# A change to a kernel

A Trainium2 kernel in raw Bass. Each change is traced through the code before it is run; then its result is given, and at the end why.

## The inputs

From the reference program:

~~~python
kernel_name = 'mk_cond_resid_d2_seqx_r4_f5b6bb'
~~~

The reference program's inputs, by name, type and shape:

~~~text
x: float32 [16, 256, 256]
cond_1024: float32 [16, 256]
L0_cond_Wx: float32 [256, 1024]
L0_cond_Wh: float32 [256, 1024]
L0_cond_b: float32 [1024]
L1_cond_base_up: float32 [256, 256]
L1_cond_base_down: float32 [256, 256]
L1_cond_ln_gamma: float32 [256]
L1_cond_ln_beta: float32 [256]
L1_cond_W1: float32 [256, 256]
L1_cond_bias1: float32 [256]
L1_cond_W2: float32 [256, 8192]
L1_cond_bias2: float32 [8192]
~~~

## The kernel

This version passes the check below. Parts that the changes do not touch are left out, as marked.

~~~python
from contextlib import ExitStack
import concourse.bass as bass
from concourse import mybir
F32 = mybir.dt.float32
ALU = mybir.AluOpType
ACT = mybir.ActivationFunctionType
AX = mybir.AxisListType
B, T, D, H = 16, 256, 256, 256
G = 4
P = 128
NQ, NM, C = 4, 2, 32
TB = 8
NBLK = T // TB
RANK = 8
GC = 3 * C
# ... lines 16 to 30 stand in the diff
    with ctx:
        def sb(name, shape):
            return ctx.enter_context(nc.sbuf_tensor(name, shape, F32))
        def psum(name):
            return ctx.enter_context(nc.psum_tensor(name, [P, 512], F32))
        def sem(name):
            return ctx.enter_context(nc.semaphore(name))
        ident = sb("ident", [P, P])
        zeros = sb("zeros", [P, P])
        ones = sb("ones", [P, P])
        gelu_0 = sb("gelu_0", [1, 1])
# ... lines 42 to 50 stand in the diff
        down_raw = sb("down_raw", [P, NM, D])
        down = sb("down", [P, NM, D])
        up_raw = sb("up_raw", [P, NM, D])
        up_t = sb("up_t", [P, 2, D])
        a1_t = sb("a1_t", [P, D])
        b2_t = sb("b2_t", [P, D])
        b1_w = sb("b1_w", [P, 2, P])
        a2_w = sb("a2_w", [P, NM, P])
        c_in = sb("c_in", [B, D])
        c_gamma = sb("c_gamma", [B, D])
        c_beta = sb("c_beta", [B, D])
        c_mid = sb("c_mid", [B, D])
        c_sq = sb("c_sq", [B, D])
        c_norm = sb("c_norm", [B, D])
        c_stat = sb("c_stat", [B, 5])
        c_t = sb("c_t", [P, 2, B])
        w1 = sb("w1", [P, 2, D])
        b1_col = sb("b1_col", [P, 2])
        hid_win = sb("hid_win", [P, 2, 3 * B])
        w2_tiles = [sb(f"w2_{n}", [P, 2, D * RANK]) for n in range(3)]
        w2 = {q: w2_tiles[n % 3] for n, q in enumerate(QUARTERS)}
# ... lines 72 to 85 stand in the diff
        tanc = [sb(f"tanc{m}", [P, C]) for m in range(NM)]
        hid = [sb(f"hid{m}", [P, C]) for m in range(NM)]
# ... lines 88 to 95 left out
        y_nat = [[sb(f"y_nat{lane}_{i}", [P, D]) for i in range(2)] for lane in lanes]
        z_bank = [psum(f"z{m}") for m in range(NM)]
        o_bank = psum("z_o")
        aux = psum("aux")
        out_bank = psum("out_bank")
        x_bank = [psum(f"x_bank{i}") for i in range(2)]
        mid_bank, up_bank = (aux, x_bank[0]), (out_bank, x_bank[1])
# ... lines 103 to 115 stand in the diff
        up_psum, up_ready = sem("up_psum"), sem("up_ready")
# ... lines 117 to 125 stand in the diff
        seeded = [sem(f"seeded{m}") for m in both]
        seeded_o, zo_ready, gate_o_ready = sem("seeded_o"), sem("zo_ready"), sem("gate_o_ready")
        z_ready = [sem(f"z_ready{m}") for m in both]
        gates_ready = [sem(f"gates_ready{m}") for m in both]
        prod_ready = [sem(f"prod_ready{m}") for m in both]
        cell_ready = [sem(f"cell_ready{m}") for m in both]
        tanc_ready = [sem(f"tanc_ready{m}") for m in both]
        hid_ready = [sem(f"hid_ready{m}") for m in both]
        ht_ready = [sem(f"ht_ready{m}") for m in both]
        xp_ready = sem("xp_ready")
        u_psum, u_ready = ([sem(f"{n}{i}") for i in lanes] for n in ("u_psum", "u_ready"))
        mid_psum, act_ready = ([sem(f"{n}{i}") for i in lanes] for n in ("mid_psum", "act_ready"))
        v_psum, v_ready = ([sem(f"{n}{i}") for i in lanes] for n in ("v_psum", "v_ready"))
        out_psum, y_ready = ([sem(f"{n}{i}") for i in lanes] for n in ("out_psum", "y_ready"))
# ... lines 140 to 157 stand in the diff
                self.par, self.turn, self.p = self.k % 2, self.k // 2, par
            def plus(self, n):
                return Blk(0, 0, self.k + n)
            def at_least(self, n):
                return self.k >= n
            def exists(self):
                return 0 <= self.k < NBLK
        def schedule(one_block):
            for pair in range(NBLK // 2):
                for par in range(2):
                    one_block(Blk(pair, par), pair < NBLK // 2 - 1)
        class Job:
            def __init__(self, blk, lane):
                self.blk, self.lane = blk, lane
                self.seq = blk.plus(-EARLY) if lane == 0 else blk
                self.xp = xp[blk.par] if lane == 0 else xp_early[blk.k]
        def follower(k):
            return Job(k.plus(-1), 0) if k.at_least(EARLY + 1) else None
        def early(k):
            n = k.k - (NBLK - 2)
            return Job(Blk(0, 0, n), 1) if 0 <= n < EARLY else None
        end = Blk(NBLK // 2, 0)
        last, last_early = follower(end), early(end)
        @block.sync
        def _(sp):
# ... lines 183 to 199 stand in the diff
                first = a.blk.k * TB
# ... lines 201 to 231 stand in the diff
                if not k.at_least(1):
                    load_w2(QUARTERS[1])
                if front:
                    load_seed(k.plus(2))
                if not k.at_least(1):
                    load_w2(QUARTERS[2])
                if not k.at_least(2) and k.k == 1:
                    sp.wait_ge(w_psum, 1)
                    load_w2(QUARTERS[3])
                done = follower(k.plus(-1))
                if done and done.seq.exists():
# ... lines 243 to 246 left out
            store_y(follower(Blk(NBLK // 2 - 1, 1)))
            store_y(last_early)
            store_y(last)
            for lane, jobs in enumerate((NBLK - EARLY, EARLY)):
                for i in range(2):
                    sp.wait_ge(stored[lane][i], 16 * ((jobs + 1 - i) // 2))
        @block.scalar
        def _(act):
            act.wait_ge(zeroed, 2)
# ... lines 256 to 267 stand in the diff
            def seed_o(buf, s):
                act.activation(o_bank[:, 0:OC], seed[buf][:, s, NM * GC:ZW], ACT.Copy).then_inc(seeded_o, 1)
            def gelu_mid(a):
                act.wait_ge(mid_psum[a.lane], a.seq.k + 1)
                if a.seq.at_least(1):
                    act.wait_ge(out_psum[a.lane], a.seq.k)
                act.activation(act_t[a.lane][:, :, :],
                               mid_bank[a.lane][:, 0:2 * P].rearrange("p (l t) -> p l t", l=2),
                               ACT.Gelu).then_inc(act_ready[a.lane], 1)
            def copy_y(a):
# ... lines 278 to 286 stand in the diff
                    act.wait_ge(hidden_psum, 1)
                    for i in range(2):
                        act.activation(hid_win[:, i, B:2 * B], aux[:, i * B:(i + 1) * B], ACT.Gelu,
                                       bias=b1_col[:, i:i + 1]).then_inc(hidden_ready, 1)
                if k == 0 and s in (4, 5):
                    act.wait_ge(up_psum, s - 3)
                    act.activation(up_t[:, s - 4, :], out_bank[:, 0:D], ACT.Copy).then_inc(up_ready, 1)
                if k >= 1 and ((k - 1) * TB + s) % W_STEPS == W_STEPS - 1:
                    n = ((k - 1) * TB + s) // W_STEPS
                    q = QUARTERS[n]
# ... lines 297 to 309 stand in the diff
                if k == 2 and s in (2, 6):
                    n = s // 4
# ... lines 312 to 330 stand in the diff
                seed_bank(0, 0, m)
            seed_o(0, 0)
            def one_block(k, front):
                a, e, done = follower(k), early(k), follower(k.plus(-1))
                for s in range(TB):
                    n = k.k * TB + (s + 1)
                    more = s < TB - 1 or front or k.p == 0
                    ahead, s_next = (k, s + 1) if s < TB - 1 else (k.plus(1), 0)
# ... lines 339 to 348 stand in the diff
                                       scale=0.5).then_inc(tanc_ready[m], 1)
                    gates_of(0)
                    gates_of(1)
# ... lines 352 to 355 left out
                    if more:
                        act.wait_ge(gates_ready[0], n)
                        seed_bank(ahead.par, s_next, 0)
                    tanh_cell(1)
                    if more:
                        act.wait_ge(gates_ready[1], n)
# ... lines 362 to 364 left out
                    if s == TB - 2 and (front or k.p == 0):
                        ahead = k.plus(1)
                        act.wait_ge(seed_loaded[ahead.par], (ahead.turn + 1) * (16 * NQ))
# ... lines 368 to 379 left out
                    if s == (6 if a else 7) and k.plus(3).exists():
                        evacuate_x(k.plus(3))
            schedule(one_block)
            copy_y(follower(Blk(NBLK // 2 - 1, 1)))
# ... lines 384 to 386 left out
            copy_y(last)
        @block.tensor
# ... lines 389 to 416 stand in the diff
                    pe.wait_ge(v_ready[0], a.seq.k)
                pe.wait_ge(wt_ready, 2)
                pe.wait_ge(xp_ready, a.blk.k * 2 + 2)
                for m in both:
                    ins = pe.matmul(mid_bank[a.lane][:, 0:P], a2_w[:, m, :], a.xp[:, m, :],
                                    start=(m == 0), stop=(m == 1))
                ins.then_inc(u_psum[a.lane], 1)
            def down_full(a, parts):
                for i in parts:
                    l, part = divmod(i, 3)
                    if i == 0:
                        pe.wait_ge(w_copied, 4)
                        pe.wait_ge(down_ready, 1)
                        pe.wait_ge(u_ready[a.lane], a.seq.k + 1)
                    cols = slice(l * P, (l + 1) * P)
                    lhs, rhs = ((down[:, part, cols], a.xp[:, part, :]) if part < 2 else
                                (b2_t[:, cols], u_own[a.lane][:, :]))
                    ins = pe.matmul(mid_bank[a.lane][:, cols], lhs, rhs, start=(part == 0), stop=(part == 2))
                    if i == 5:
                        ins.then_inc(mid_psum[a.lane], 1)
            def up_rank(a):
                pe.wait_ge(act_ready[a.lane], a.seq.k + 1)
                for l in range(2):
                    ins = pe.matmul(mid_bank[a.lane][:, 0:P], b1_w[:, l, :], act_t[a.lane][:, l, :],
                                    start=(l == 0), stop=(l == 1))
                ins.then_inc(v_psum[a.lane], 1)
            def up_full(a, parts):
                for i in parts:
                    m, part = divmod(i, 3)
                    if i == 0:
                        if a.seq.at_least(1):
                            pe.wait_ge(y_copied[a.lane], a.seq.k)
                        pe.wait_ge(up_ready, 2)
                        pe.wait_ge(v_ready[a.lane], a.seq.k + 1)
                    cols = slice(m * P, (m + 1) * P)
                    lhs, rhs = ((up_t[:, part, cols], act_t[a.lane][:, part, :]) if part < 2 else
                                (a1_t[:, cols], v_own[a.lane][:, :]))
                    ins = pe.matmul(up_bank[a.lane][:, cols], lhs, rhs, start=(part == 0), stop=(part == 2))
                    if i == 5:
                        ins.then_inc(out_psum[a.lane], 1)
            def transpose_y(a, halves):
                if 0 in halves:
                    pe.wait_ge(y_ready[a.lane], a.seq.k + 1)
                for m in halves:
                    ins = pe.transpose(up_bank[a.lane][:, m * P:(m + 1) * P], y_t[a.lane][:, m, :], ident[:, :])
                if 1 in halves:
                    ins.then_inc(yt_psum[a.lane], 1)
            def make_weights(k, s):
                if k == 0 and s == 2:
                    pe.wait_ge(ln_step, 7)
                    pe.wait_ge(xt_ready, 3)
                    for i in range(2):
                        ins = pe.transpose(aux[:, i * B:(i + 1) * B], c_norm[:, i * P:(i + 1) * P], ident[0:B, 0:B])
                    ins.then_inc(cond_t_psum, 1)
                if k == 0 and s == 3:
                    pe.wait_ge(w_loaded["w1"], 32)
                    pe.wait_ge(cond_t_ready, 1)
                    for i in range(2):
                        for kc in range(2):
                            ins = pe.matmul(aux[:, i * B:(i + 1) * B], w1[:, kc, i * P:(i + 1) * P], c_t[:, kc, :],
                                            start=(kc == 0), stop=(kc == 1))
                    ins.then_inc(hidden_psum, 1)
                if k == 0 and s in (4, 5):
                    if s == 4:
                        pe.wait_ge(w_loaded["up"], 32)
                    else:
                        pe.wait_ge(up_ready, 1)
                    for m in both:
                        ins = pe.transpose(out_bank[:, m * P:(m + 1) * P], up_raw[:, m, (s - 4) * P:(s - 3) * P],
                                           ident[:, :])
                    ins.then_inc(up_psum, 1)
                if k >= 1:
                    n, i = divmod((k - 1) * TB + s, W_STEPS)
                    q, odd, part = QUARTERS[n], i // 3, i % 3
                    if n == 0 and i == 0:
                        pe.wait_ge(w_loaded["b2row"], 16)
# ... lines 493 to 499 left out
                    for j in range(NQ):
# ... lines 501 to 503 left out
                        else:
                            lhs = hid_win[:, part - 1, window]
                            rhs = w2[q][:, part - 1, :].rearrange("p (d r) -> p r d", r=RANK)[:, r, :]
                        ins = pe.matmul(out_bank[32 * j:32 * (j + 1), 0:D], lhs, rhs, start=(i == 0),
                                        stop=(i == W_STEPS - 1))
                    if i == W_STEPS - 1:
                        ins.then_inc(w_psum, 1)
                if k == 2 and s in (2, 6):
                    n = s // 4
                    pe.wait_ge(w_copied, n + 1)
                    if n == 0:
                        pe.wait_ge(xt_ready, k + 3)
                    else:
                        pe.wait_ge(wt_ready, 1)
                    for i in range(2):
                        ins = pe.transpose(aux[:, i * P:(i + 1) * P], w_tmp[:, n, i * P:(i + 1) * P], ident[:, :])
                    ins.then_inc(wt_psum, 1)
            pe.wait_ge(zeroed, 2)
            for i in range(WARM_UP):
                ins = pe.matmul((*z_bank, o_bank)[i % 3][:, 0:GC], zeros[:, :], zeros[:, 0:GC], start=True, stop=True)
            ins.then_inc(bits_set, 1)
            pe.wait_ge(consts_made, 6)
# ... lines 526 to 538 stand in the diff
                pieces = PIECES[2 if a else 1 if k.at_least(1) else 0]
                for s in range(TB):
                    n = k.k * TB + (s + 1)
                    if s > 0:
                        h_prev = h_t[k.par][:, :, s - 1, 0:B]
                    elif k.at_least(1):
# ... lines 545 to 562 stand in the diff
                    if s == 0 and done and done.seq.exists():
                        transpose_y(done, (1,))
                    if s == 7 and not front and k.p == 1:
                        pe.wait_ge(v_ready[1], last_early.seq.k)
                        down_rank(last_early)
                    if s in x_steps and k.plus(3).exists():
                        if not k.at_least(1):
                            pe.wait_ge(hidden_ready, 2)
                        if k.at_least(EARLY - 1) and not k.at_least(EARLY):
                            pe.wait_ge(wt_ready, 2)
                        if a and s == x_steps[0]:
                            pe.wait_ge(v_ready[0], a.seq.k + 1)
                        transpose_x(k.plus(3), [m for m in both if x_steps[m] == s])
                    if a:
                        if s == 0:
                            if front:
                                pe.wait_ge(xt_ready, f.k + 1)
# ... lines 580 to 588 left out
                    if e:
                        if s == 0:
                            pe.wait_ge(xz_ready, NBLK * XQ)
# ... lines 592 to 598 left out
                        if s == 7:
                            transpose_y(e, both)
                    if front:
                        if not k.at_least(1):
# ... lines 603 to 611 stand in the diff
            schedule(one_block)
            transpose_y(follower(Blk(NBLK // 2 - 1, 1)), (1,))
# ... lines 614 to 623 left out
            transpose_y(last_early, both)
            transpose_y(last, both)
        @block.vector
        def _(dve):
            def evacuate_projection(f, q):
# ... lines 629 to 636 stand in the diff
                                  own_row[:, :].unsqueeze(2).to_broadcast([P, B, TB]), ALU.mult).then_inc(done, 1)
            def mask_u(a):
                dve.wait_ge(u_psum[a.lane], a.seq.k + 1)
                mask(mid_bank[a.lane], u_own[a.lane], u_ready[a.lane])
            def mask_v(a):
                dve.wait_ge(v_psum[a.lane], a.seq.k + 1)
                mask(mid_bank[a.lane], v_own[a.lane], v_ready[a.lane])
            def add_residual(a):
                dve.wait_ge(out_psum[a.lane], a.seq.k + 1)
# ... lines 646 to 684 stand in the diff
            dve.wait_ge(ln_step, 2)
            dve.tensor_scalar(c_mid[:, :], c_in[:, :], c_stat[:, 1:2], None, ALU.add).then_inc(ln_step, 1)
            dve.wait_ge(ln_step, 3)
            dve.tensor_tensor(c_sq[:, :], c_mid[:, :], c_mid[:, :], ALU.mult).then_inc(ln_step, 1)
            dve.wait_ge(ln_step, 4)
            dve.reduce_sum(c_stat[:, 2:3], c_sq[:, :], AX.X).then_inc(ln_step, 1)
# ... lines 691 to 697 stand in the diff
                now = gates[s % 2][m]
                dve.wait_ge(gates_ready[m], n)
                dve.scalar_tensor_tensor(prod[m][:, :], now[:, 0:2 * C], 1.0, now[:, 2 * C:4 * C],
                                         ALU.add, ALU.mult).then_inc(prod_ready[m], 1)
            def new_cell(s, m, n):
                dve.wait_ge(prod_ready[m], n)
                dve.scalar_tensor_tensor(gates[(s + 1) % 2][m][:, GC:GC + C], prod[m][:, C:2 * C], 0.5,
                                         prod[m][:, 0:C], ALU.mult, ALU.add).then_inc(cell_ready[m], 1)
            def new_hidden(s, m, n):
                dve.wait_ge(tanc_ready[m], n)
                dve.scalar_tensor_tensor(hid[m][:, :], gate_o[:, C * m:C * (m + 1)], 1.0, tanc[m][:, :],
                                         ALU.add, ALU.mult).then_inc(hid_ready[m], 1)
            def transpose_hidden(k, s, m, n):
                dve.wait_ge(hid_ready[m], n)
                dve.transpose(h_t[k.par][:, m, s, :], hid[m][:, :]).then_inc(ht_ready[m], 1)
# ... lines 713 to 718 stand in the diff
                    dve.wait_ge(ln_pow, 2)
                    dve.tensor_tensor(c_norm[:, :], c_sq[:, :], c_beta[:, :], ALU.add).then_inc(ln_step, 1)
                if k == 0 and s == 2:
                    dve.wait_ge(cond_t_psum, 1)
                    dve.tensor_copy(c_t[:, :, :], aux[:, 0:2 * B].rearrange("p (k b) -> p k b", k=2))\
                       .then_inc(cond_t_ready, 1)
                if k == 1 and s == 0:
                    dve.wait_ge(w_loaded["down"], 16 * NM)
                    dve.tensor_scalar(down[:, :, :], down_raw[:, :, :], 0.5, None, ALU.mult).then_inc(down_ready, 1)
            def one_block(k, front):
                a, e, f = follower(k), early(k), k.plus(2)
                for s in range(TB):
                    n = k.k * TB + (s + 1)
# ... lines 732 to 739 stand in the diff
                    if s == 7 and not front and k.p == 1:
                        mask_u(last_early)
# ... lines 742 to 751 left out
                    if s == 6 and a:
                        add_residual(a)
# ... lines 754 to 762 stand in the diff
                        make_weights(k.k, s)
            schedule(one_block)
# ... lines 765 to 770 left out
        def _(pool):
            pool.memset(ident[:, :], 0.0).then_inc(consts_made, 1)
            pool.wait_ge(consts_made, 1)
            pool.affine_select(out=ident[:, :], in_=ident[:, :], compare_op=ALU.not_equal, fill=1.0, base=0,
                               pattern=[[-1, P]], channel_multiplier=1).then_inc(consts_made, 1)
            pool.memset(neg_half[:, :], -0.5).then_inc(consts_made, 1)
            pool.memset(one_win[:, :], 0.0).then_inc(consts_made, 1)
# ... lines 778 to 798 stand in the diff
                for m in both:
# ... lines 800 to 822 stand in the diff
def kernel(**inputs):
    import numpy as _np
# ... lines 825 to 837 left out
~~~

## The check

Each version is built for the chip and then run in the instruction-level simulator with its race detector on. The run must end, and the outputs must be finite and agree with the reference within bounds. A version can fail by a data race, a semaphore race, a deadlock, NaN or inf, wrong values, a read of memory that it has not written, or a refusal by the build. The simulator fills memory that was never written with NaN and refuses most reads of bytes that still belong to an earlier tile.

## Change 1, to the kernel above

~~~diff
--- before.py
+++ after.py
@@ -16,15 +16,16 @@
 OC = NM * C
 ZW = NM * GC + OC
 OG = NM
-Z_EARLY = 52
 XQ = NQ
 XW = G * H // XQ
 LN_EPS = 1e-5
 QUARTERS = (1, 2, 0, 3)
 W_STEPS = 6
 EARLY = 3
-N_PIECES = 16
-PIECES = ((0, 0, 0, 4, 4, 7, 10, 14, 16), (0, 2, 4, 6, 8, 10, 12, 14, 16), (0, 2, 6, 7, 8, 10, 11, 12, 16))
+N_PIECES = 8
+PIECES = ((0, 0, 0, 2, 2, 4, 5, 7, 8), (0, 1, 2, 3, 4, 5, 6, 7, 8), (0, 1, 3, 4, 5, 6, 6, 6, 8))
+EVACUATE_AT = (1, 3, 5, 7)
+N_X = 4
 WARM_UP = 4
 def lstm_adapter(nc, x, cond, Wx, Wh, b, base_up, base_down, gamma, beta, W1, bias1, W2, bias2, out):
     ctx = ExitStack()
@@ -42,9 +43,7 @@
         one_win = sb("one_win", [1, 3 * B])
         own_row = sb("own_row", [P, B])
         neg_half = sb("neg_half", [B, 1])
-        wx_raw = sb("wx_raw", [P, NM, G * H])
-        wh_raw = sb("wh_raw", [P, NM, G * H])
-        b_raw = sb("b_raw", [P, G * H])
+        b_row = sb("b_row", [1, G * H])
         wx = sb("wx", [P, NM, G * H])
         wh = sb("wh", [P, NM, G * H])
         b_all = sb("b_all", [P, G * H])
@@ -72,14 +71,10 @@
         b2_row = sb("b2_row", [1, 4, D * RANK])
         w_tmp = sb("w_tmp", [P, 2, D])
         x_nat = [sb(f"x_nat{i}", [P, D]) for i in range(2)]
-        x_perm = [sb(f"x_perm{i}", [P, D]) for i in range(2)]
-        x_t = [sb(f"x_t{i}", [P, NM, P]) for i in range(2)]
-        x_keep = [sb(f"x_keep{i}", [P, NM, P]) for i in range(2)]
+        x_t = [sb(f"x_t{i}", [P, NM, P]) for i in range(N_X)]
         proj = [sb(f"proj{i}", [P, G * H]) for i in range(2)]
         seed = [sb(f"seed{i}", [P, TB, ZW]) for i in range(2)]
-        cond_q = sb("cond_q", [P, NM * C])
-        cond_2 = sb("cond_2", [P, NM * C])
-        h_first = sb("h_first", [P, NM, 32])
+        h_first = sb("h_first", [P, NM, B])
         gates = [[sb(f"gates{i}_{m}", [P, GC + C]) for m in range(NM)] for i in range(2)]
         gate_o = sb("gate_o", [P, OC])
         prod = [sb(f"prod{m}", [P, 2 * C]) for m in range(NM)]
@@ -103,13 +98,14 @@
         consts_made = sem("consts_made")
         zeroed = sem("zeroed")
         w_loaded = {n: sem(f"{n}_loaded") for n in
-                    ("wx", "wh", "b", "down", "up", "cond", "cq", "w1", "b2row")}
+                    ("wx_if", "wx_og", "wh", "b", "down", "up", "ln", "cond", "w1", "b2row")}
         w2_loaded = [sem(f"w2_loaded{q}") for q in range(4)]
         wx_ready, wh_ready = sem("wx_ready"), sem("wh_ready")
         b_psum = sem("b_psum")
         b_ready, down_ready = sem("b_ready"), sem("down_ready")
         bits_set = sem("bits_set")
-        cond_doubled = sem("cond_doubled")
+        seeds_zeroed = sem("seeds_zeroed")
+        h0_psum = sem("h0_psum")
         ln_step, ln_pow = sem("ln_step"), sem("ln_pow")
         cond_t_psum, cond_t_ready = sem("cond_t_psum"), sem("cond_t_ready")
         hidden_psum, hidden_ready = sem("hidden_psum"), sem("hidden_ready")
@@ -117,9 +113,7 @@
         w_psum, w_copied = sem("w_psum"), sem("w_copied")
         wt_psum, wt_ready = sem("wt_psum"), sem("wt_ready")
         x_loaded = [sem(f"x_loaded{i}") for i in range(2)]
-        x_permuted = sem("x_permuted")
         xt_psum, xt_ready = sem("xt_psum"), sem("xt_ready")
-        x_kept = sem("x_kept")
         xz_psum, xz_ready = sem("xz_psum"), sem("xz_ready")
         seed_loaded = [sem(f"seed_loaded{i}") for i in range(2)]
         both = range(NM)
@@ -140,18 +134,12 @@
         yt_psum, y_copied = ([sem(f"{n}{i}") for i in lanes] for n in ("yt_psum", "y_copied"))
         stored = [[sem(f"stored{lane}_{i}") for i in range(2)] for lane in lanes]
         block = ctx.enter_context(nc.Block())
-        def perm(ap):
-            return ap.rearrange("p (j m c) -> p m j c", j=NQ, m=NM)
-        def reorder(dst, src, scale):
-            quadrants = dst.rearrange("p (j n) -> p j n", n=ZW)
-            for g in range(G):
-                place = {0: 0, 1: 1, 3: 2}.get(g)
-                if place is None:
-                    o = quadrants[:, :, NM * GC:ZW].rearrange("p j (m c) -> p j m c", c=C)
-                else:
-                    o = quadrants[:, :, 0:NM * GC].rearrange("p j (m g c) -> p g j m c", m=NM, c=C)[:, place]
-                yield (o, src(g).rearrange("p (j m c) -> p j m c", m=NM, c=C),
-                       scale * (2.0 if g == G - 1 else 1.0))
+        def gate_cols(t, gate):
+            quadrants = t[:, :].rearrange("p (j n) -> p j n", n=ZW)
+            if gate == 2:
+                return quadrants[:, :, NM * GC:ZW].rearrange("p j (m c) -> p m j c", c=C)
+            place = {0: 0, 1: 1, 3: 2}[gate]
+            return quadrants[:, :, 0:NM * GC].rearrange("p j (m g c) -> p g m j c", m=NM, c=C)[:, place]
         class Blk:
             def __init__(self, it, par, shift=0):
                 self.k = it * 2 + par + shift
@@ -183,17 +171,17 @@
             def load_x(f):
                 first = f.k * TB
                 if f.at_least(2):
-                    sp.wait_ge(x_permuted, f.k - 1)
+                    sp.wait_ge(xt_psum, f.k - 1)
                 sp.dma_start(x_nat[f.par][:, :], x[:, first:first + TB, :]).then_inc(x_loaded[f.par], 16)
             def load_seed(f):
                 consumed = f.k * TB - TB
                 if f.at_least(2):
                     for gone in (*seeded, seeded_o):
                         sp.wait_ge(gone, consumed)
-                    sp.wait_ge(xz_ready, f.k * XQ + XQ)
+                else:
+                    sp.wait_ge(seeds_zeroed, f.k + 1)
+                sp.wait_ge(xz_ready, f.k * XQ + XQ)
                 for j in range(NQ):
-                    if not f.at_least(2):
-                        sp.wait_ge(xz_ready, f.k * XQ + (j + 1))
                     sp.dma_start(seed[f.par][32 * j:32 * j + B, :, :], proj[f.par][:, ZW * j:ZW * (j + 1)])\
                       .then_inc(seed_loaded[f.par], 16)
             def store_y(a):
@@ -201,31 +189,33 @@
                 sp.wait_ge(y_copied[a.lane], a.seq.k + 1)
                 sp.dma_start(out[:, first:first + TB, :], y_nat[a.lane][a.seq.par][:, :])\
                   .then_inc(stored[a.lane][a.seq.par], 16)
-            by_half = "(j m c) n -> m j c n"
-            def load_halves(dst, src, name):
-                for m in both:
-                    sp.dma_start(dst[:, m, :], src.rearrange(by_half, j=NQ, m=NM)[m]).then_inc(w_loaded[name], 16)
+            by_half = "(m p) n -> p m n"
+            def load_cols(dst, src, lo, src_lo, n, name):
+                sp.dma_start(dst[:, :, lo:lo + n], src.rearrange(by_half, m=NM)[:, :, src_lo:src_lo + n])\
+                  .then_inc(w_loaded[name], 16)
             w2_q = W2.rearrange("(k p) (q n) -> q p k n", p=P, q=4)
             def load_w2(q):
                 sp.dma_start(w2[q][:, :, :], w2_q[q]).then_inc(w2_loaded[q], 16)
             load_x(Blk(0, 0))
-            sp.wait_ge(zeroed, 1)
-            sp.dma_start(b_raw[0:1, :], b.rearrange("(a n) -> a n", a=1)).then_inc(w_loaded["b"], 16)
-            load_halves(wx_raw, Wx, "wx")
+            sp.dma_start(b_row[:, :], b.rearrange("(a n) -> a n", a=1)).then_inc(w_loaded["b"], 16)
+            load_cols(wx, Wx, 0, 0, 2 * H, "wx_if")
+            load_cols(wx, Wx, 2 * H, 2 * H, 2 * H, "wx_og")
+            sp.dma_start(c_in[:, :], cond).then_inc(w_loaded["cond"], 16)
+            load_cols(wh, Wh, 2 * H, 3 * H, H, "wh")
+            load_cols(wh, Wh, 0, 0, 2 * H, "wh")
+            load_cols(wh, Wh, 3 * H, 2 * H, H, "wh")
             load_x(Blk(0, 1))
-            sp.dma_start(c_in[:, :], cond).then_inc(w_loaded["cond"], 16)
-            sp.dma_start(c_gamma[:, :], gamma.partition_broadcast(B)).then_inc(w_loaded["cond"], 16)
-            sp.dma_start(c_beta[:, :], beta.partition_broadcast(B)).then_inc(w_loaded["cond"], 16)
-            load_halves(wh_raw, Wh, "wh")
+            sp.dma_start(c_gamma[:, :], gamma.partition_broadcast(B)).then_inc(w_loaded["ln"], 16)
+            sp.dma_start(c_beta[:, :], beta.partition_broadcast(B)).then_inc(w_loaded["ln"], 16)
             load_seed(Blk(0, 0))
             load_x(Blk(0, 0, 2))
             sp.dma_start(w1[:, :, :], W1.rearrange("(k p) n -> p k n", p=P)).then_inc(w_loaded["w1"], 16)
             sp.dma_start(b1_col[:, :], bias1.rearrange("(k p) -> p k", p=P),
                          allow_slow_non_contiguous=True).then_inc(w_loaded["w1"], 16)
-            load_halves(up_raw, base_up, "up")
+            load_cols(up_raw, base_up, 0, 0, D, "up")
             load_w2(QUARTERS[0])
             load_seed(Blk(0, 1))
-            load_halves(down_raw, base_down, "down")
+            load_cols(down_raw, base_down, 0, 0, D, "down")
             def one_block(k, front):
                 if k.plus(3).exists():
                     load_x(k.plus(3))
@@ -256,12 +246,11 @@
             act.activation(gelu_0[:, :], zeros[0:1, 0:1], ACT.Gelu)
             def evacuate_x(f):
                 act.wait_ge(xt_psum, f.k + 1)
-                if f.at_least(2):
-                    act.wait_ge(xz_psum, (f.k - 1) * XQ)
-                    act.wait_ge(x_kept, f.k - 1)
-                act.activation(x_t[f.par][:, :, :],
+                if f.at_least(N_X):
+                    act.wait_ge(xp_ready, (f.k - N_X + 1) * 2)
+                act.activation(x_t[f.k % N_X][:, :, :],
                                aux[:, 0:NM * P].rearrange("p (m t) -> p m t", m=NM), ACT.Copy,
-                               scale=0.5).then_inc(xt_ready, 1)
+                               scale=2.0).then_inc(xt_ready, 1)
             def seed_bank(buf, s, m):
                 act.activation(z_bank[m][:, 0:GC], seed[buf][:, s, GC * m:GC * (m + 1)], ACT.Copy)\
                    .then_inc(seeded[m], 1)
@@ -278,9 +267,7 @@
                 act.wait_ge(yt_psum[a.lane], a.seq.k + 1)
                 if a.seq.at_least(2):
                     act.wait_ge(stored[a.lane][a.seq.par], a.seq.turn * 16)
-                act.activation(perm(y_nat[a.lane][a.seq.par][:, :]),
-                               up_bank[a.lane][:, 0:D].rearrange("p (m j c) -> p m j c", m=NM, j=NQ),
-                               ACT.Copy).then_inc(y_copied[a.lane], 1)
+                act.activation(y_nat[a.lane][a.seq.par][:, :], up_bank[a.lane][:, 0:D], ACT.Copy).then_inc(y_copied[a.lane], 1)
             def make_weights(k, s):
                 if k == 0 and s == 3:
                     act.wait_ge(w_loaded["w1"], 32)
@@ -297,13 +284,11 @@
                     act.wait_ge(w_psum, n + 1)
                     src = out_bank[:, 0:D]
                     if q == 0:
-                        ins = act.activation(a1_t[:, :].rearrange("p (m j c) -> p m j c", m=NM, j=NQ), perm(src),
-                                             ACT.Copy)
+                        ins = act.activation(a1_t[:, :], src, ACT.Copy)
                     elif q == 1:
                         ins = act.activation(w_tmp[:, 0, :], src, ACT.Copy)
                     elif q == 2:
-                        ins = act.activation(w_tmp[:, 1, :].rearrange("p (m j c) -> p m j c", m=NM, j=NQ), perm(src),
-                                             ACT.Copy, scale=0.5)
+                        ins = act.activation(w_tmp[:, 1, :], src, ACT.Copy, scale=0.5)
                     else:
                         ins = act.activation(b2_t[:, :], src, ACT.Copy)
                     ins.then_inc(w_copied, 1)
@@ -312,19 +297,14 @@
                     act.wait_ge(wt_psum, n + 1)
                     act.activation((b1_w, a2_w)[n][:, :, :], aux[:, 0:2 * P].rearrange("p (l t) -> p l t", l=2),
                                    ACT.Copy).then_inc(wt_ready, 1)
+            def double_g(t, lo, ready):
+                act.activation(t[:, :, lo:lo + H], t[:, :, lo:lo + H], ACT.Copy, scale=2.0).then_inc(ready, 1)
             evacuate_x(Blk(0, 0))
-            act.wait_ge(zeroed, 3)
-            for j in range(NQ):
-                act.dma_start(cond_q[32 * j:32 * j + B, :], cond[:, NM * C * j:NM * C * (j + 1)])\
-                   .then_inc(w_loaded["cq"], 16)
-            def reorder_all(dst, raw, name, scale_all, ready):
-                act.wait_ge(w_loaded[name], 16 * NM)
-                for kc in both:
-                    for o, i, scale in reorder(dst[:, kc, :], lambda g: raw[:, kc, g * H:(g + 1) * H], scale_all):
-                        act.activation(o, i, ACT.Copy, scale=scale).then_inc(ready, 1)
-            reorder_all(wx, wx_raw, "wx", 1.0, wx_ready)
+            act.wait_ge(w_loaded["wx_og"], 16)
+            double_g(wx, 3 * H, wx_ready)
             evacuate_x(Blk(0, 1))
-            reorder_all(wh, wh_raw, "wh", 0.5, wh_ready)
+            act.wait_ge(w_loaded["wh"], 48)
+            double_g(wh, 2 * H, wh_ready)
             act.wait_ge(bits_set, 1)
             act.wait_ge(seed_loaded[0], 16 * NQ)
             for m in both:
@@ -339,10 +319,10 @@
                     def gates_of(m):
                         act.wait_ge(z_ready[m], n)
                         act.activation(gates[s % 2][m][:, 0:GC], z_bank[m][:, 0:GC], ACT.Tanh,
-                                       scale=0.5).then_inc(gates_ready[m], 1)
+                                       scale=0.25).then_inc(gates_ready[m], 1)
                     def tanh_o(m):
                         cols = slice(C * m, C * (m + 1))
-                        return act.activation(gate_o[:, cols], o_bank[:, cols], ACT.Tanh, scale=0.5)
+                        return act.activation(gate_o[:, cols], o_bank[:, cols], ACT.Tanh, scale=0.25)
                     def tanh_cell(m):
                         act.wait_ge(cell_ready[m], n)
                         act.activation(tanc[m][:, :], gates[(s + 1) % 2][m][:, GC:GC + C], ACT.Tanh,
@@ -389,28 +369,30 @@
         def _(pe):
             def transpose_x(f, halves):
                 if 0 in halves:
-                    pe.wait_ge(x_permuted, f.k + 1)
+                    pe.wait_ge(x_loaded[f.par], (f.turn + 1) * 16)
                 for m in halves:
-                    ins = pe.transpose(aux[:, m * P:(m + 1) * P], x_perm[f.par][:, m * P:(m + 1) * P], ident[:, :])
+                    ins = pe.transpose(aux[:, m * P:(m + 1) * P], x_nat[f.par][:, m * P:(m + 1) * P], ident[:, :])
                 if 1 in halves:
                     ins.then_inc(xt_psum, 1)
             def project(f, pieces):
                 for i in pieces:
-                    q, half, kc = i // 4, i // 2 % 2, i % 2
+                    q, kc = i // 2, i % 2
                     if i == 0:
                         pe.wait_ge(xt_ready, f.k + 1)
-                    if i == 4 and not f.at_least(1):
-                        pe.wait_ge(b_ready, G)
-                    if i % 4 == 0 and (f.at_least(1) or q >= 2):
+                    if kc == 0 and not f.at_least(1):
+                        if q == 0:
+                            pe.wait_ge(w_loaded["wx_if"], 16)
+                        if q == 1:
+                            pe.wait_ge(b_ready, 3)
+                        if q == 2:
+                            pe.wait_ge(w_loaded["wx_og"], 16)
+                        if q == 3:
+                            pe.wait_ge(wx_ready, 1)
+                    if kc == 0 and (f.at_least(1) or q >= 2):
                         pe.wait_ge(xz_ready, f.k * XQ + (q - 1))
-                    cols = slice(half * XW // 2, (half + 1) * XW // 2)
-                    dst, rhs = x_bank[q % 2][:, cols], wx[:, kc, q * XW:(q + 1) * XW][:, cols]
-                    if not f.at_least(2):
-                        dst = dst.rearrange("p (g n) -> p g n", g=G // 2)
-                        rhs = wx_raw[:, kc, :].rearrange("p (g j n) -> p j g n", g=G, j=NQ)\
-                            [:, q, half * G // 2:(half + 1) * G // 2]
-                    ins = pe.matmul(dst, x_t[f.par][:, kc, :], rhs, start=(kc == 0), stop=(kc == 1))
-                    if i % 4 == 3:
+                    ins = pe.matmul(x_bank[q % 2][:, 0:XW], x_t[f.k % N_X][:, kc, :], wx[:, kc, q * XW:(q + 1) * XW],
+                                    start=(kc == 0), stop=(kc == 1))
+                    if kc == 1:
                         ins.then_inc(xz_psum, 1)
             def down_rank(a):
                 if a.lane == 0 and a.seq.at_least(1):
@@ -526,13 +508,16 @@
             transpose_x(Blk(0, 0), both)
             pe.wait_ge(w_loaded["b"], 16)
             for i, bank in enumerate((out_bank, x_bank[1])):
-                pe.matmul(bank[:, :], ones[:, :], b_raw[:, i * 2 * H:(i + 1) * 2 * H],
+                pe.matmul(bank[:, :], ones[0:1, :], b_row[0:1, i * 2 * H:(i + 1) * 2 * H],
                           start=True, stop=True).then_inc(b_psum, 1)
-            pe.wait_ge(w_loaded["wx"], 16 * NM)
             project(Blk(0, 0), range(N_PIECES))
+            pe.wait_ge(w_loaded["cond"], 16)
+            for m in both:
+                ins = pe.transpose(out_bank[:, m * B:(m + 1) * B], c_in[:, m * P:(m + 1) * P], ident[0:B, 0:B])
+            ins.then_inc(h0_psum, 1)
             transpose_x(Blk(0, 1), both)
             project(Blk(0, 1), range(N_PIECES // 2))
-            pe.wait_ge(wh_ready, 2 * G)
+            pe.wait_ge(wh_ready, 1)
             def one_block(k, front):
                 a, e, done, f = follower(k), early(k), follower(k.plus(-1)), k.plus(2)
                 x_steps = (5, 6) if a else (7, 7)
@@ -545,18 +530,23 @@
                         h_prev = h_t[1 - k.par][:, :, TB - 1, 0:B]
                     else:
                         h_prev = h_first[:, :, 0:B]
-                    z, o = (0, GC), (0, OC)
-                    order = ((0, 0, z), (0, 1, (0, Z_EARLY)), (1, 0, z), (0, 1, (Z_EARLY, GC)), (1, 1, z),
-                             (0, OG, o), (1, OG, o))
-                    for i, (kc, m, (lo, hi)) in enumerate(order):
+                    order = ((0, 0), (0, 1), (1, 0), (1, 1), (0, OG), (1, OG))
+                    for i, (kc, m) in enumerate(order):
                         if kc not in [other[0] for other in order[:i]]:
                             pe.wait_ge(ht_ready[kc], n)
-                        if kc == 0 and lo == 0:
+                        if kc == 0:
                             pe.wait_ge(seeded_o if m == OG else seeded[m], n)
+                        gates_of = wh[:, kc, :].rearrange("p (g u) -> p g u", g=G)
                         for j in range(NQ):
-                            col = j * ZW + m * GC
-                            ins = pe.matmul((*z_bank, o_bank)[m][32 * j:32 * j + B, lo:hi], h_prev[:, kc, :],
-                                            wh[:, kc, col + lo:col + hi], start=False, stop=(kc == 1),
+                            rows = slice(32 * j, 32 * j + B)
+                            if m == OG:
+                                dst = o_bank[rows, 0:OC].rearrange("p (m c) -> p m c", m=NM)
+                                rhs = gates_of[:, G - 1, :].rearrange("p (m u) -> p m u", m=NM)[:, :, C * j:C * (j + 1)]
+                            else:
+                                unit = m * P + C * j
+                                dst = z_bank[m][rows, 0:GC].rearrange("p (g c) -> p g c", c=C)
+                                rhs = gates_of[:, 0:G - 1, unit:unit + C]
+                            ins = pe.matmul(dst, h_prev[:, kc, :], rhs, start=False, stop=(kc == 1),
                                             skip_group_check=True)
                         if kc == 1:
                             ins.then_inc(zo_ready if m == OG else z_ready[m], 1)
@@ -603,9 +593,7 @@
                             if s == 0:
                                 transpose_x(f, both)
                             if s < 2:
-                                project(Blk(0, 1), range(8 + 4 * s, 12 + 4 * s))
-                            if s == 2:
-                                pe.wait_ge(wx_ready, 2 * G)
+                                project(Blk(0, 1), range(4 + 2 * s, 6 + 2 * s))
                         project(f, range(pieces[s], pieces[s + 1]))
                     if not k.at_least(EARLY + 1):
                         make_weights(k.k, s)
@@ -629,8 +617,10 @@
                 dve.wait_ge(xz_psum, f.k * XQ + (q + 1))
                 if q == 0 and f.at_least(2):
                     dve.wait_ge(seed_loaded[f.par], f.turn * (16 * NQ))
-                dve.tensor_tensor(proj[f.par][:, q * XW:(q + 1) * XW], x_bank[q % 2][:, 0:XW],
-                                  b_all[:, q * XW:(q + 1) * XW], ALU.add).then_inc(xz_ready, 1)
+                units = "p (m j c) -> p m j c"
+                dve.tensor_tensor(gate_cols(proj[f.par], q), x_bank[q % 2][:, 0:XW].rearrange(units, m=NM, c=C),
+                                  b_all[:, q * XW:(q + 1) * XW].rearrange(units, m=NM, c=C), ALU.add)\
+                   .then_inc(xz_ready, 1)
             def mask(bank, dst, done):
                 dve.tensor_tensor(dst[:, :].rearrange("p (b t) -> p b t", b=B),
                                   bank[:, 0:P].rearrange("p (b t) -> p b t", b=B),
@@ -646,39 +636,23 @@
                 dve.tensor_tensor(y_t[a.lane][:, :, :], a.xp[:, :, :],
                                   up_bank[a.lane][:, 0:NM * P].rearrange("p (m t) -> p m t", m=NM), ALU.add)\
                    .then_inc(y_ready[a.lane], 1)
-            dve.memset(b_raw[:, :], 0.0).then_inc(zeroed, 1)
             dve.memset(zeros[:, :], 0.0).then_inc(zeroed, 1)
-            dve.memset(cond_q[:, :], 0.0).then_inc(zeroed, 1)
             dve.memset(hid_win[:, :, :], 0.0).then_inc(zeroed, 1)
             for m in both:
                 dve.memset(gates[0][m][:, GC:GC + C], 0.0).then_inc(zeroed, 1)
-            for i in range(2):
-                dve.memset(seed[i][:, :, :], 0.0).then_inc(zeroed, 1)
-            def evacuate_first(f, q):
-                dve.wait_ge(xz_psum, f.k * XQ + (q + 1))
-                src = x_bank[q % 2][:, 0:XW].rearrange("p (g m c) -> p g m c", g=G, m=NM)
-                dst, bias = (t[:, q * XW:(q + 1) * XW] for t in (proj[f.par], b_all))
-                for gate, place, scale in ((0, 0, 1.0), (1, 1, 1.0), (2, None, 1.0), (3, 2, 2.0)):
-                    def part(t):
-                        if place is None:
-                            return t[:, NM * GC:ZW].rearrange("p (m c) -> p m c", m=NM)
-                        return t[:, 0:NM * GC].rearrange("p (m g c) -> p g m c", m=NM, c=C)[:, place]
-                    ins = dve.scalar_tensor_tensor(part(dst), src[:, gate], scale, part(bias), ALU.mult, ALU.add)
-                ins.then_inc(xz_ready, 1)
-            def b_bank(g):
-                return (out_bank, x_bank[1])[g // 2][:, g % 2 * H:(g % 2 + 1) * H]
-            for g, (o, i, scale) in enumerate(reorder(b_all[:, :], b_bank, 1.0)):
-                dve.wait_ge(b_psum, g // 2 + 1)
-                dve.tensor_scalar(o, i, scale, None, ALU.mult).then_inc(b_ready, 1)
-            dve.wait_ge(b_ready, G)
+            dve.wait_ge(b_psum, 1)
+            dve.tensor_scalar(b_all[:, 0:2 * H], out_bank[:, :], 2.0, None, ALU.mult).then_inc(b_ready, 1)
+            dve.wait_ge(b_psum, 2)
+            dve.tensor_scalar(b_all[:, 2 * H:3 * H], x_bank[1][:, 0:H], 2.0, None, ALU.mult).then_inc(b_ready, 1)
+            dve.tensor_scalar(b_all[:, 3 * H:4 * H], x_bank[1][:, H:2 * H], 4.0, None, ALU.mult).then_inc(b_ready, 1)
+            dve.wait_ge(b_ready, 3)
             for q in range(XQ):
-                evacuate_first(Blk(0, 0), q)
-            dve.wait_ge(w_loaded["cq"], 16 * NQ)
-            dve.tensor_scalar(cond_2[:, :], cond_q[:, :], 2.0, None, ALU.mult).then_inc(cond_doubled, 1)
-            dve.wait_ge(cond_doubled, 1)
+                evacuate_projection(Blk(0, 0), q)
+            dve.wait_ge(h0_psum, 1)
             for m in both:
-                dve.transpose(h_first[:, m, :], cond_2[:, m * C:(m + 1) * C]).then_inc(ht_ready[m], 1)
-            dve.wait_ge(w_loaded["cond"], 48)
+                dve.tensor_scalar(h_first[:, m, :], out_bank[:, m * B:(m + 1) * B], 2.0, None, ALU.mult)\
+                   .then_inc(ht_ready[m], 1)
+            dve.wait_ge(w_loaded["cond"], 16)
             dve.reduce_sum(c_stat[:, 0:1], c_in[:, :], AX.X).then_inc(ln_step, 1)
             dve.wait_ge(ln_step, 1)
             dve.tensor_scalar(c_stat[:, 1:2], c_stat[:, 0:1], -1.0 / D, None, ALU.mult).then_inc(ln_step, 1)
@@ -691,7 +665,7 @@
             dve.wait_ge(ln_step, 5)
             dve.tensor_scalar(c_stat[:, 3:4], c_stat[:, 2:3], 1.0 / D, LN_EPS, ALU.mult, ALU.add).then_inc(ln_step, 1)
             for q in range(2):
-                evacuate_first(Blk(0, 1), q)
+                evacuate_projection(Blk(0, 1), q)
             dve.wait_ge(consts_made, 2)
             dve.reduce_sum(own_row[:, :], ident[:, :].rearrange("p (r b) -> p b r", b=B), AX.X).then_inc(zeroed, 1)
             def cell_products(s, m, n):
@@ -713,6 +687,7 @@
             def make_weights(k, s):
                 if k == 0 and s == 0:
                     dve.wait_ge(ln_pow, 1)
+                    dve.wait_ge(w_loaded["ln"], 32)
                     dve.scalar_tensor_tensor(c_sq[:, :], c_mid[:, :], c_stat[:, 4:5], c_gamma[:, :],
                                              ALU.mult, ALU.mult).then_inc(ln_pow, 1)
                 if k == 0 and s == 1:
@@ -732,8 +707,8 @@
                     if s == 0 and k.at_least(2):
                         dve.wait_ge(xp_ready, k.k * 2 - 2)
                     cell_products(s, 0, n)
+                    new_cell(s, 0, n)
                     cell_products(s, 1, n)
-                    new_cell(s, 0, n)
                     new_cell(s, 1, n)
                     new_hidden(s, 0, n)
                     transpose_hidden(k, s, 0, n)
@@ -754,9 +729,9 @@
                     if s == 6 and e:
                         add_residual(e)
                     if not k.at_least(1) and s < 2:
-                        evacuate_first(Blk(0, 1), 2 + s)
-                    if front and k.at_least(1) and s in (1, 3, 6, 7):
-                        evacuate_projection(f, (1, 3, 6, 7).index(s))
+                        evacuate_projection(Blk(0, 1), 2 + s)
+                    if front and k.at_least(1) and s in EVACUATE_AT:
+                        evacuate_projection(f, EVACUATE_AT.index(s))
                     if not k.at_least(1) and s in (2, 5, 6, 7):
                         evacuate_projection(f, max(0, s - 4))
                     if not k.at_least(EARLY + 1):
@@ -778,21 +753,8 @@
             pool.wait_ge(consts_made, 4)
             pool.memset(one_win[:, B:2 * B], 1.0).then_inc(consts_made, 1)
             pool.memset(ones[:, :], 1.0).then_inc(consts_made, 1)
-            def permute_x(f):
-                pool.wait_ge(x_loaded[f.par], (f.turn + 1) * 16)
-                if f.at_least(2):
-                    pool.wait_ge(xt_psum, f.k - 1)
-                natural = perm(x_nat[f.par][:, :])
-                pool.tensor_tensor(x_perm[f.par][:, :].rearrange("p (m j c) -> p m j c", m=NM, j=NQ),
-                                   natural, natural, ALU.add).then_inc(x_permuted, 1)
-            def keep_x(f):
-                pool.wait_ge(xt_ready, f.k + 1)
-                if f.at_least(2):
-                    pool.wait_ge(xp_ready, f.k * 2 - 2)
-                pool.tensor_tensor(x_keep[f.par][:, :, :], x_t[f.par][:, :, :], x_t[f.par][:, :, :], ALU.add)\
-                    .then_inc(x_kept, 1)
             def add_h(k):
-                pool.wait_ge(x_kept, k.k + 1)
+                pool.wait_ge(xt_ready, k.k + 1)
                 dst = xp[k.par] if k.at_least(EARLY) else xp_early[k.k]
                 if k.at_least(EARLY + 2):
                     pool.wait_ge(y_ready[0], k.k - EARLY - 1)
@@ -800,23 +762,16 @@
                     pool.wait_ge(ht_ready[m], k.k * TB + (TB + 1))
                     tokens = "p (b t) -> p b t"
                     pool.tensor_tensor(dst[:, m, :].rearrange(tokens, b=B),
-                                       x_keep[k.par][:, m, :].rearrange(tokens, b=B),
+                                       x_t[k.k % N_X][:, m, :].rearrange(tokens, b=B),
                                        h_t[k.par][:, m, :, 0:B].rearrange("p t b -> p b t"), ALU.add)\
                         .then_inc(xp_ready, 1)
-            permute_x(Blk(0, 0))
             pool.dma_start(b2_row[:, :, :], bias2.rearrange("(a q n) -> a q n", a=1, q=4)).then_inc(w_loaded["b2row"], 16)
-            for par in (1, 2):
-                permute_x(Blk(0, 0, par))
-            for par in range(2):
-                keep_x(Blk(0, par))
+            for i in range(2):
+                pool.memset(seed[i][:, :, :], 0.0).then_inc(seeds_zeroed, 1)
             pool.wait_ge(ln_step, 6)
             pool.tensor_tensor(c_stat[:, 4:5], c_stat[:, 3:4], neg_half[:, :], ALU.pow).then_inc(ln_pow, 1)
             def one_block(k, front):
-                if k.plus(3).exists():
-                    permute_x(k.plus(3))
                 add_h(k)
-                if front:
-                    keep_x(k.plus(2))
             schedule(one_block)
 _INS = ["x", "cond_1024", "L0_cond_Wx", "L0_cond_Wh", "L0_cond_b", "L1_cond_base_up", "L1_cond_base_down",
         "L1_cond_ln_gamma", "L1_cond_ln_beta", "L1_cond_W1", "L1_cond_bias1", "L1_cond_W2", "L1_cond_bias2"]
~~~

### Trace

1. Inventory, in diff order.
 - Constants: `Z_EARLY` removed, 8 pieces, new `PIECES`, `EVACUATE_AT`, `N_X = 4`.
 - SBUF: `wx_raw`, `wh_raw`, `b_raw`, `x_perm`, `x_keep`, `cond_q`, `cond_2` removed; `b_row` added; `x_t` has four slots; `h_first` has width B.
 - Semaphores: `wx_if`, `wx_og`, `ln`, `seeds_zeroed`, `h0_psum` added; `x_permuted`, `x_kept`, `cond_doubled`, `cq`, `wx` removed.
 - `gate_cols` replaces `perm` and `reorder`.
 - SP: `load_cols` replaces `load_halves`; `load_x` and `load_seed` waits change.
 - ACT: x scaled by 2, `double_g`, tanh scale 0.25, plain copies.
 - PE: transposes from `x_nat`, whole-gate projection, bias from one row, initial hidden state through `out_bank`, strided `wh` reads.
 - DVE: gate-ordered projection evacuation, bias scaling, `h_first`, fewer memsets, `ln` wait, `new_cell` moved.
 - Pool: permute and keep work removed, `seed` memsets added, `add_h` reads `x_t`.

2. Unit order. Does the natural layout agree with the 32x32 DVE transpose? `hid[m]` rows 32j+b, column c go to partition 32j+c, column b. The recurrent matmul takes `unit = m * P + C * j` and writes rows 32j..32j+15, so half m, partition 32j+c is unit 128m+32j+c. `by_half = "(m p) n -> p m n"` gives the same order to `wh`, `wx`, `up_raw` and `down_raw`. `copy_y`, `a1_t` and `w_tmp` drop the permutation together. The layout agrees.

3. Gate order. `wx` keeps source order 0,1,2,3. `wh` takes source gate 3 at 2H and source gate 2 at 3H, so `gates_of[:, 0:G - 1]` is gates 0,1,3 and `G - 1` is the output gate. `gate_cols` puts 0,1,3 in places 0,1,2 and gate 2 in the o columns. With XW = 256, q is exactly one gate. Both sides are [P,2,4,32].

4. Scales. `x_t` is 2x and the bias is 2b (4b for g), so a projected gate is 2z and g, with `wx` doubled from 3H, is 4z. The stored hidden is 2h, `wh` is unscaled except doubled g, and `h_first` is 2*cond. Tanh at 0.25 gives z/2 for the sigmoid gates and z for g. `add_h` forms 2x + 2h, equal to the old `x_keep` sum. The values are consistent.

5. Startup PSUM reuse. `b_psum` uses `out_bank` and `x_bank[1]`. Project block 0, q=0 writes `x_bank[0]`; q=1 waits `b_ready` 3, after all three bias reads. Q=2 waits `xz_ready` 1, q=3 waits 2. The cond transposes write `out_bank` only afterwards, so the DVE read of it is over. Block 1, q=0 waits 3 and q=1 waits 4. The recurrent matmuls wait `ht_ready`, so `h_first` is read out of `out_bank` before any reuse at s=4. The bias matmul has K=1 on both operands, from partition 0, and 512 columns, one bank.

6. Are wx and wh read half-scaled? Q=3 waits `wx_ready` 1 and q=2 reads 2H:3H, disjoint from the in-place doubling of 3H:4H. PE waits `wh_ready` 1, and ACT doubled after `w_loaded["wh"]` 48, which three `load_cols` calls supply. The count is met.

7. Seeds. Pool increments `seeds_zeroed` per buffer; `load_seed` for blocks 0 and 1 waits 1 and 2 before its DMAs into rows 32j..32j+15. ACT reads all 128 partitions after `seed_loaded`, whose DMAs followed the memset. Each Pool core runs its shares in order, so the second memset cannot finish everywhere before the first. Closed. `zeroed` now reaches 2 after `zeros` and `hid_win`; both visible waits for 2 cover `zeros`.

8. x slots. `x_t[f.k % 4]` for f=4 waits `xp_ready` 2, which is both halves of `add_h(0)`. Block 0's projection read of that slot precedes PE's transpose of block 4 in queue order, and ACT waits `xt_psum`. `load_x` of block 2 waits `xt_psum` 1, the transpose that read `x_nat[0]`. Closed.

9. DMA counts behind `load_cols`. The old `load_halves` looped `for m in both` and issued two DMAs of 16 each, reaching 32. The new helper holds a single `sp.dma_start(...)` with `.then_inc(w_loaded[name], 16)`. Which waits were written for the old total?
 - `wx_if`, `wx_og`: waits of 16, one call each. Met.
 - `wh`: three calls, 48. Met.
 - `cond` 16 and `ln` 32: one and two DMAs. Met.
 - `w1`: two DMAs, wait 32. Met.
 - `up`: one call, `load_cols(up_raw, base_up, 0, 0, D, "up")`, total 16. PE's `make_weights` at k=0, s=4 still has `pe.wait_ge(w_loaded["up"], 32)`, which is in no hunk.
 - `down`: one call, total 16. DVE at k=1, s=0 still has `dve.wait_ge(w_loaded["down"], 16 * NM)`, that is 32.
 The Trainium skill's DMA page says a completed DMA gives its stated increment, 16 here, so "up" stops at 16. No printed line adds to it again. The first of the left-out SP lines 243 to 246 sits inside the guard on a finished follower, which no block before EARLY + 2 can pass, so it cannot help at block 0.

10. Does the program reach that wait? SP passes `load_seed(Blk(0, 0))` once `xz_ready` is 4, then issues `up`, then waits at `load_seed(Blk(0, 1))` for 8. PE runs `project(Blk(0, 1), range(4, 6))` at s=0 and `range(6, 8)` at s=1, and DVE evacuates q=2 and q=3 there, so 8 arrives. At s=2 PE needs the LayerNorm chain, which needs `ln` 32 at s=0, loaded earlier. At s=3 `w1` is 32. PE then arrives at s=4 and stops for ever. ACT needs `up_psum` 1 and later `z_ready`, DVE needs gates, SP needs ACT's seed copies; all starve.

11. Something earlier than s=4? `new_cell(s, 0, n)` now follows `cell_products(s, 0, n)` and waits `prod_ready[0]`, whose producer is just ahead of it. Projection of block 2 starts at s=2 with `xz_ready` 7, supplied. DVE takes q=0 at s=2 after `xz_psum` 9, supplied by pieces 0 and 1 of that step. PE's aux transposes at s=2 wait `xt_ready` 3. No race or refusal shows in this stretch.

12. Forecast. The layout, scaling and startup orderings hold. The "up" wait of 32 against a total of 16 blocks PE in block 0, step 4 on every schedule; the "down" wait would block DVE in block 1 the same way. The first failure should be a deadlock.

Verdict before the run: it deadlocks (chance of passing: 3 in 100).

### Result

The version deadlocked.

~~~text
DeadlockException: Deadlock detected!
simulate(): machine quiescent with 35 timeline(s) still parked — deadlock:
  core 0 I-14337: parked on SemWait { wait: SyncWait { sync_type: semaphore, id: 151, ant_name: Some("gates_ready0"), wait_mode: sem_ge_imm, wait_value: Some(6), wait_reg: None }, receive_overhead_ns: 7 }
  core 0 I-18862: parked on SemWait { wait: SyncWait { sync_type: semaphore, id: 161, ant_name: Some("ht_ready0"), wait_mode: sem_ge_imm, wait_value: Some(9), wait_reg: None }, receive_overhead_ns: 35 }
[cut]
~~~

## Trying a fix

Step 9 found it: "up" totals 16 against 32. The message fits: `gates_ready0` at 6 is step 5, whose recurrent matmuls follow PE's blocked `make_weights` at step 4; `ht_ready0` at 9 is Pool's `add_h(0)`. The same slip leaves "down" at 16 against `16 * NM`.

~~~diff
--- before.py
+++ after.py
@@ -461,5 +461,5 @@
                 if k == 0 and s in (4, 5):
                     if s == 4:
-                        pe.wait_ge(w_loaded["up"], 32)
+                        pe.wait_ge(w_loaded["up"], 16)
                     else:
                         pe.wait_ge(up_ready, 1)
@@ -699,5 +699,5 @@
                        .then_inc(cond_t_ready, 1)
                 if k == 1 and s == 0:
-                    dve.wait_ge(w_loaded["down"], 16 * NM)
+                    dve.wait_ge(w_loaded["down"], 16)
                     dve.tensor_scalar(down[:, :, :], down_raw[:, :, :], 0.5, None, ALU.mult).then_inc(down_ready, 1)
             def one_block(k, front):
~~~

Each of the two semaphores is raised by one DMA that fills both halves, so a wait of 16 counts that DMA in full and still guards every read of `up_raw` and `down_raw`. No space or count elsewhere moves. The risk is a fault that the deadlock hid in later blocks, such as the four-slot reuse of `x_t` or the new projection pieces. Recounting `xp_ready`, `xt_ready` and `xz_ready` there shows the orderings met, so a pass is likely. Chance of passing: 84 in 100.

The patched version passed the check.

The patched version passed; it was not run on a chip. The patch cures the fault: each wait now asks for the full count of its one DMA, so no load goes unguarded and no overlap or part of the change is given up. The wait for "down" was mended in the same try, so no run shows its hang alone. Issuing one DMA per half for "up" and "down" would also meet the old waits, at the cost of the merged loads.

## Why change 1 failed

The rule comes from the code: a wait can pass only if the increments on its semaphore add up to at least its value. Before the change, `load_halves` looped `for m in both`, and its second DMA supplied the other 16 that each wait counted. The Trainium skill's DMA page says that the full increment of 16 means that all data has landed, so 16 is complete for one DMA. A chip would hang as well, since nothing printed raises the count further.

The trace in hindsight. The forecast was right. Step 9 decided it by counting one DMA of 16 against a wait of 32, and step 10 placed the stop at block 0, s = 4. The pass of the patched version, which differs only in the two waits, bears out both. Step 9 touched the left-out lines 243 to 246, but rested on the printed guard of the first of them, which first passes at k = 5.

To carry over. When a change alters how many DMAs a load helper issues, add up the increments each named semaphore now receives and compare them with every wait on that name, including waits in code that the change does not touch.
